# A change to a kernel

A Trainium2 kernel in raw Bass. Each change is traced through the code before it is run; then its result is given, and at the end why.

## The inputs

The reference program's inputs, by name, type and shape:

~~~text
x: float32 [6250, 512]
src: int32 [100000]
dst: int32 [100000]
L0_gnn_W_src: float32 [512, 512]
L0_gnn_b_src: float32 [512]
L0_gnn_W_dst: float32 [512, 512]
L0_gnn_b_dst: float32 [512]
L0_gnn_W_val: float32 [512, 512]
L0_gnn_b_val: float32 [512]
L0_gnn_attn_l: float32 [8, 64]
L0_gnn_attn_r: float32 [8, 64]
L0_ffn_Wr: float32 [512, 8]
L0_ffn_br: float32 [8]
L0_ffn_W1: float32 [8, 512, 256]
L0_ffn_b1: float32 [8, 256]
L0_ffn_W2: float32 [8, 256, 512]
L0_ffn_b2: float32 [8, 512]
~~~

## The kernel

This version passes the check below. Parts that the changes do not touch are left out, as marked.

~~~python
from contextlib import ExitStack
import concourse.bass as bass
from concourse import mybir
F32 = mybir.dt.float32
BF16 = mybir.dt.bfloat16
I32 = mybir.dt.int32
ALU = mybir.AluOpType
ACT = mybir.ActivationFunctionType
AX_X = mybir.AxisListType.X
RMAX = bass.bass_isa.ReduceOp.max
P = 128
N = 6250
E = 100000
D = 512
KC = D // P
H = 8
HD = D // H
NT = -(-N // P)
NLAST = N - (NT - 1) * P
ET = 784
EPAD = ET * P
# ... lines 22 to 30 stand in the diff
NX = 8
HID = 256
FT = NT + NX - 1
XROW = D + 2
# ... lines 35 to 41 stand in the diff
    def __call__(self, ins):
        ins.then_inc(self.sem, 1)
        self.n, self.made = self.n + 1, self.made + 1
        self.eng.wait_ge(self.sem, self.n)
def wait(eng, sem, value):
    if not isinstance(value, int) or value > 0:
        eng.wait_ge(sem, value)
def looped(eng, chain, first, last, body):
    per, base, before = (chain.per, chain.n, chain.made) if chain else (0, 0, 0)
    with eng.Fori(first, last) as k:
        if chain:
            chain.n = base + (k - first) * per
        body(k)
    if chain:
        assert chain.made - before == per
        chain.n = base + (last - first) * per
# ... lines 58 to 61 left out
        before = chain.made if chain else 0
# ... lines 63 to 73 left out
def carry_wait(dve, c):
    dve.tensor_scalar(c.junk[:, 0:1], c.junk[:, 1:2], 1.0, None, ALU.mult)
def tensors(nc, ctx, tag):
    sb = lambda name, shape, dt=F32: ctx.enter_context(nc.sbuf_tensor(f"{tag}_{name}", shape, dt))
    ps = lambda name, shape, dt=F32: ctx.enter_context(nc.psum_tensor(f"{tag}_ps_{name}", shape, dt))
    sem = lambda name: ctx.enter_context(nc.semaphore(f"{tag}_{name}"))
    return sb, ps, sem
def constants(nc, c):
    with ExitStack() as ctx:
# ... lines 83 to 86 left out
        def _(pool):
            pool.iota(c.lane_i[:, :], pattern=[[1, P]], base=0, channel_multiplier=0).then_inc(made, 1)
            pool.iota(c.part_i[:, :], pattern=[[0, 1]], base=0, channel_multiplier=1).then_inc(made, 1)
            pool.iota(c.step_i[:, :], pattern=[[P, SCH]], base=0, channel_multiplier=1).then_inc(made, 1)
            pool.iota(c.count_i[:, :], pattern=[[1, STEPS + 1]], base=0, channel_multiplier=0).then_inc(made, 1)
        @block.vector
        def _(dve):
# ... lines 94 to 102 left out
            link(dve.tensor_copy(c.part[:, :], c.part_i[:, :]))
            dve.tensor_scalar(c.ident[:, :], c.lane[:, :], c.part[:, 0:1], None, ALU.is_equal)
            dve.tensor_scalar(c.upper[:, :], c.lane[:, :], c.part[:, 0:1], None, ALU.is_gt)
def node_phase(nc, c, x, W_src, b_src, W_dst, b_dst, W_val, b_val, attn_l, attn_r, table):
    with ExitStack() as ctx:
        sb, ps, sem = tensors(nc, ctx, "nod")
# ... lines 109 to 121 left out
        row = sb("row", [P, 2, ROW])
        ps_t = [ps(f"t{i}", [P, D]) for i in range(2)]
        ps_v = [ps(f"v{i}", [P, D]) for i in range(2)]
        ps_e = [ps(f"e{i}", [P, 2 * H]) for i in range(2)]
        weights_in, weights_ready = sem("weights_in"), sem("weights_ready")
# ... lines 127 to 134 left out
        def _(sp):
# ... lines 136 to 138 left out
            for i, a in enumerate((attn_l, attn_r)):
                sp.dma_start(attn[:, i], a.rearrange("(o h) f -> o (h f)", o=1).broadcast_to([P, D])).then_inc(weights_in, 16)
            for i, b in enumerate((b_val, b_src, b_dst)):
                sp.dma_start(bias[:, i], b.rearrange("(o n) -> o n", o=1).broadcast_to([P, D])).then_inc(weights_in, 16)
            def load(i, r):
                wait(sp, xn_ready, i - 3)
                n = NLAST if isinstance(i, int) and i == NT - 1 else P
                sp.dma_start(xt[0:n, r], x[bass.ds(i * P, n), :]).then_inc(x_in[r], 16)
            def store(i, s):
                sp.wait_ge(row_ready, i + 1)
                sp.dma_start(table[bass.ds(i * P, P), :], row[:, s]).then_inc(row_out[s], 16)
# ... lines 150 to 159 left out
        def _(dve):
            link = Chain(dve, ordered)
            dve.wait_ge(weights_in, 16 * 8)
            for i in range(2):
                for k in range(KC):
                    link(dve.tensor_tensor(wlog[:, i, k], wlog[:, i, k], attn[:, i], ALU.mult))
                link(dve.tensor_tensor(bias[:, 1 + i], bias[:, 1 + i], attn[:, i], ALU.mult))
                for k in range(KC):
                    link(dve.tensor_reduce(wel[:, k, i], wlog[:, i, k].rearrange("p (h f) -> p h f", h=H), AX_X, ALU.add))
                ins = dve.tensor_reduce(bel[:, i], bias[:, 1 + i].rearrange("p (h f) -> p h f", h=H), AX_X, ALU.add)
                link(ins)
            dve.engine_nop().then_inc(weights_ready, 1)
            def normalise(i, r, turn):
                s = r % 2
                dve.wait_ge(x_in[r], 16 * (turn + 1))
# ... lines 175 to 180 left out
                wait(dve, transposed, i - 1)
                dve.tensor_scalar(xn[:, s], xt[:, r], mv[:, s, 0:1], rstd[:, s], ALU.subtract, ALU.mult).then_inc(xn_ready, 1)
            def evacuate(i, s, turn):
                dve.wait_ge(projected, i + 1)
                wait(dve, row_out[s], 16 * turn)
                link(dve.tensor_tensor(c.logit[:, bass.ds(i * 2 * H, 2 * H)], ps_e[s][:, :],
                                       bel[:, :, :].rearrange("p a h -> p (a h)"), ALU.add))
                dve.tensor_scalar(row[:, s, D:ROW], c.logit[:, bass.ds(i * 2 * H, H)], 1.0, None, ALU.mult)
                dve.tensor_tensor(row[:, s, 0:D], ps_v[s][:, :], bias[:, 0], ALU.add).then_inc(row_ready, 1)
            normalise(0, 0, 0)
            normalise(1, 1, 0)
            def step(i, r, k):
                if exists(i + 2):
                    normalise(i + 2, (r + 2) % 4, k + (r + 2) // 4)
                evacuate(i, r % 2, 2 * k + r // 2)
            tiles(dve, link, NT, 4, step)
        @block.scalar
        def _(act):
# ... lines 199 to 201 left out
            def copy(i, s):
                act.wait_ge(transposed, i + 1)
                wait(act, projected, i - 1)
# ... lines 205 to 215 left out
        def _(pe):
            def transpose(i, s):
                pe.wait_ge(xn_ready, i + 1)
                wait(pe, copied, i - 1)
                for k in range(KC):
                    ins = pe.transpose(ps_t[s][:, k * P:(k + 1) * P], xn[:, s, k * P:(k + 1) * P], c.ident[:, :])
                ins.then_inc(transposed, 1)
            def project(i, s):
                pe.wait_ge(copied, i + 1)
                wait(pe, row_ready, i - 1)
                for k in range(KC):
                    pe.matmul(ps_v[s][:, :], xT[:, s, k * P:(k + 1) * P], wval[:, k], start=k == 0, stop=k == KC - 1)
                for k in range(KC):
                    ins = pe.matmul(ps_e[s][:, :], xT[:, s, k * P:(k + 1) * P],
                                    wel[:, k].rearrange("p a h -> p (a h)"), start=k == 0, stop=k == KC - 1)
                ins.then_inc(projected, 1)
            pe.wait_ge(weights_ready, 1)
# ... lines 233 to 238 left out
def edge_phase(nc, c, src, dst, src_pad, dst_pad):
    with ExitStack() as ctx:
        sb, ps, sem = tensors(nc, ctx, "edg")
        pad = sb("pad", [1, 2, EPAD - E], I32)
        dst_i = sb("dst_i", [P, ET], I32)
# ... lines 244 to 246 left out
        last_i = sb("last_i", [P, NT], I32)
        last = sb("last", [P, NT])
        lcol_i = sb("lcol_i", [NT, 1], I32)
        lcol = sb("lcol", [NT, 1])
        block_of = sb("block_of", [P, SCH, 1])
        tile_f = sb("tile_f", [P, SCH])
        tile_i = sb("tile_i", [P, SCH], I32)
        rows_i = sb("rows_i", [P, 2, SCH, P], I32)
# ... lines 255 to 264 stand in the diff
        z2 = sb("z2", [P, NT, H])
        rest = sb("rest", [P, NT * 2 * H])
        ps_c = ps("c", [P, NT])
        ps_l = ps("l", [NT, 1])
        ps_b = ps("b", [1, 2, 512])
        ps_r = [ps(f"r{i}", [P, P]) for i in range(2)]
        pads_ready, padded, dst_in = sem("pads_ready"), sem("padded"), sem("dst_in")
        counted, summed, tiles_ready = sem("counted"), sem("summed"), sem("tiles_ready")
# ... lines 273 to 278 left out
        def _(sp):
            sp.dma_start(src_pad[0:E].rearrange("(a b) -> a b", b=800), src.rearrange("(a b) -> a b", b=800)).then_inc(padded, 16)
            sp.dma_start(dst_pad[0:E].rearrange("(a b) -> a b", b=800), dst.rearrange("(a b) -> a b", b=800)).then_inc(padded, 16)
            sp.wait_ge(pads_ready, 2)
            sp.dma_start(src_pad[E:EPAD].rearrange("(o n) -> o n", o=1), pad[:, 0]).then_inc(padded, 16)
            sp.dma_start(dst_pad[E:EPAD].rearrange("(o n) -> o n", o=1), pad[:, 1]).then_inc(padded, 16)
            sp.wait_ge(padded, 64)
            sp.dma_start(dst_i[:, :], dst_pad.rearrange("(p n) -> p n", p=P)).then_inc(dst_in, 16)
        @block.gpsimd
# ... lines 288 to 294 stand in the diff
            pool.wait_ge(tiles_ready, 1)
            for which, pad_rows in enumerate((src_pad, dst_pad)):
                for ch in range(SCH):
                    pool.indirect_dma_start(
                        out=rows_i[:, which, ch], out_offset=None, in_=pad_rows.rearrange("(t e) -> t e", e=P),
                        in_offset=bass.IndirectOffsetOnAxis(ap=tile_i[:, ch:ch + 1], axis=0)).then_inc(rows_in, 16)
            pool.wait_ge(rows_in, 16 * 2 * SCH)
        @block.vector
        def _(dve):
            link = Chain(dve, ordered)
            el = c.logit[:, :].rearrange("p (t a h) -> p t a h", a=2, h=H)
            link(dve.tensor_reduce(top[:, 0], el[:, :, 0].rearrange("p t h -> p h t"), AX_X, ALU.max))
# ... lines 307 to 314 stand in the diff
                end = float(P * (b + 1)) if b < NT - 1 else float(2 * FAR)
                link(dve.tensor_scalar(scratch[:, :], dst_f[:, :], end, 0.0, ALU.is_lt, ALU.add, accum_out=below[:, b]))
            dve.engine_nop().then_inc(counted, 1)
            dve.wait_ge(summed, 1)
            for n, ints, out, add in ((ps_c[:, :], last_i[:, :], last[:, :], c.count[:, 0:NT]),
                                      (ps_l[:, :], lcol_i[:, :], lcol[:, :], c.part[0:NT, 0:1])):
                link(dve.tensor_scalar(out, n, -1.0, 0.0, ALU.add, ALU.max))
                link(dve.tensor_copy(ints, out))
                link(dve.tensor_scalar(ints, ints, 7, None, ALU.arith_shift_right))
                link(dve.tensor_copy(out, ints))
                link(dve.tensor_tensor(out, out, add, ALU.add))
            for ch in range(SCH):
                link(dve.tensor_scalar(scratch[:, 0:NT], last[:, :], c.step[:, ch:ch + 1], 0.0, ALU.is_lt, ALU.add,
                                       accum_out=block_of[:, ch]))
            link(dve.tensor_tensor(tile_f[:, :], c.step[:, :], block_of[:, :, 0], ALU.subtract))
            link(dve.tensor_scalar(tile_f[:, :], tile_f[:, :], float(ET - 1), None, ALU.min))
            dve.tensor_copy(tile_i[:, :], tile_f[:, :]).then_inc(tiles_ready, 1)
            dve.tensor_scalar(passed[:, :], c.count[0:NT, :], lcol[:, 0:1], None, ALU.is_gt).then_inc(passed_ready, 1)
            dve.wait_ge(brow_done, 1)
            link(dve.tensor_copy(brow[:, 0:512], ps_b[:, 0, :]))
# ... lines 335 to 346 stand in the diff
            link(dve.scalar_tensor_tensor(shift, z[:, :, :], NEG_SLOPE, z[:, :, :], ALU.mult, ALU.max))
            link(dve.tensor_copy(rest[:, :], c.logit[:, :]))
            rests = rest[:, :].rearrange("p (t l) -> p t l", t=NT)
            parts = c.logit3[:, 0:NT * 6 * H].rearrange("p (t a l) -> p t a l", t=NT, a=3)
            dve.memset(c.logit3[:, NT * 6 * H:], 0.0)
            for part in range(3):
                link(dve.tensor_copy(parts[:, :, part], rests))
                if part < 2:
                    link(dve.tensor_tensor(rests, rests, parts[:, :, part], ALU.subtract))
            dve.wait_ge(rows_in, 16 * 2 * SCH)
            link(dve.tensor_copy(rows_f[:, :, :, :], rows_i[:, :, :, :]))
            link(dve.tensor_scalar(block_of[:, :, :], block_of[:, :, :], float(P), None, ALU.mult))
            for ch in range(SCH):
                ins = dve.tensor_scalar(rows_f[:, 1, ch], rows_f[:, 1, ch], block_of[:, ch], None, ALU.subtract)
            link(ins)
            dve.engine_nop().then_inc(rows_ready, 1)
            for n in range(2 * SCH):
                dve.wait_ge(turned, n + 1)
                out = c.step_src if n < SCH else c.step_dst
                ch = n % SCH
                dve.tensor_copy(out[:, ch * P:(ch + 1) * P], ps_r[n % 2][:, :]).then_inc(kept, 1)
        @block.tensor
        def _(pe):
            pe.wait_ge(counted, 1)
            pe.matmul(ps_c[:, :], c.ones[:, :], below[:, :, 0], start=True, stop=True)
            pe.matmul(ps_l[:, :], below[:, :, 0], c.ones[:, 0:1], start=True, stop=True).then_inc(summed, 1)
            pe.wait_ge(passed_ready, 1)
            pe.matmul(ps_b[:, 0, :], c.ones[0:NT, 0:1], passed[:, 0:512], start=True, stop=True)
            pe.matmul(ps_b[:, 1, 0:STEPS + 1 - 512], c.ones[0:NT, 0:1], passed[:, 512:STEPS + 1],
                      start=True, stop=True).then_inc(brow_done, 1)
            pe.wait_ge(rows_ready, 1)
            for n in range(2 * SCH):
                wait(pe, kept, n - 1)
                pe.transpose(ps_r[n % 2][:, :], rows_f[:, n // SCH, n % SCH], c.ident[:, :]).then_inc(turned, 1)
def message_phase(nc, c, table, sums):
    with ExitStack() as ctx:
        sb, ps, sem = tensors(nc, ctx, "msg")
        index = sb("index", [P, Q, G], I32)
        rows = sb("rows", [P, Q, G, ROW])
        lane16 = sb("lane16", [P, P], BF16)
        ident16 = sb("ident16", [P, P], BF16)
        hot16 = sb("hot16", [P, Q, G, P], BF16)
# ... lines 389 to 404 stand in the diff
        hot_ready, hot_turned, hot_copied = sem("hot_ready"), sem("hot_turned"), sem("hot_copied")
        er_ready, logits_ready, weights_ready = sem("er_ready"), sem("logits_ready"), sem("weights_ready")
        messages_ready, summed = sem("messages_ready"), sem("summed")
        widened, staged, first_part, parts_ready = sem("widened"), sem("staged"), sem("first_part"), sem("parts_ready")
        block_done, block_read, out_free = sem("block_done"), sem("block_read"), sem("out_free")
        block_out = [sem(f"block_out{i}") for i in range(2)]
        ordered, filled = sem("ordered"), sem("filled")
        block = ctx.enter_context(nc.Block())
        @block.sync
        def _(sp):
            sp.sem_inc(out_free, 2)
            def store(b, s, turn):
                sp.wait_ge(block_read, b + 1)
                sp.dma_start(sums[bass.ds(b * P, P), :], out[:, s * SUM:(s + 1) * SUM]).then_inc(block_out[s], 16)
                sp.wait_ge(block_out[s], 16 * (turn + 1))
# ... lines 420 to 425 left out
        def _(pool):
            pool.memset(junk[:, :], 0.0).then_inc(filled, 1)
            pool.wait_ge(filled, 1)
            def gather(g, q):
                pool.wait_ge(indexed, g + 1)
                pool.tensor_tensor(junk[:, q:q + 1], junk[:, Q:Q + 1], junk[:, Q:Q + 1], ALU.add).then_inc(filled, 1)
                for j in range(G):
                    pool.indirect_dma_start(
                        out=rows[:, q, j], out_offset=None, in_=table,
                        in_offset=bass.IndirectOffsetOnAxis(ap=index[:, q, j:j + 1], axis=0)).then_inc(gathered[q], 16)
            def one_pass(k):
                for q in range(Q):
# ... lines 438 to 444 stand in the diff
            dve.tensor_copy(ident16[:, :], c.ident[:, :])
            link(dve.tensor_copy(lane16[:, :], c.lane[:, :]))
            def hots(g, q):
                wait(dve, summed, g - Q + 1)
# ... lines 449 to 465 stand in the diff
                dve.tensor_tensor(parts[:, :, 2], less[:, b], parts[:, :, 1], ALU.subtract).then_inc(parts_ready, 1)
            def messages(g, q, b):
                dve.wait_ge(weights_ready, g + 1)
# ... lines 469 to 501 stand in the diff
                act.copy(hot[:, q], hot16[:, q]).then_inc(widened, 1)
            def copy_turned(g, b):
# ... lines 504 to 519 stand in the diff
            blocks_read = act.alloc_register("blocks_read")
# ... lines 521 to 530 stand in the diff
                            half = act.snap((b & 1) * SUM)
                            act.copy(out[:, bass.ds(half, D)], ps_sum[:, :])
                            act.copy(out[:, bass.ds(half + D, 3 * H)], ps_den[:, :]).then_inc(block_read, 1)
                            act.reg_add(blocks_read, blocks_read, 1)
                        with act.Else():
# ... lines 536 to 557 stand in the diff
        def _(pe):
            def turn(g, q, b):
                pe.wait_ge(hot_ready, g + 1)
                wait(pe, hot_copied, g - 1)
# ... lines 562 to 593 stand in the diff
                            if j == G - 1:
# ... lines 595 to 619 stand in the diff
    with ExitStack() as ctx:
        sb, ps, sem = tensors(nc, ctx, "upd")
        wr = sb("wr", [P, KC, NX])
        brb = sb("brb", [P, NX])
        agg = sb("agg", [P, 4, SUM])
        xt = sb("xt", [P, 4, D])
        den = sb("den", [P, 2, H])
        rst = sb("rst", [P, 2, D])
# ... lines 628 to 633 left out
        ps_t = [ps(f"t{i}", [P, D]) for i in range(2)]
        ps_r = [ps(f"r{i}", [P, NX]) for i in range(2)]
# ... lines 636 to 644 left out
        def _(sp):
            sp.dma_start(wr[:, :, :], Wr.rearrange("(k p) n -> p k n", p=P)).then_inc(weights_in, 16)
            sp.dma_start(brb[:, :], br.rearrange("(o n) -> o n", o=1).broadcast_to([P, NX])).then_inc(weights_in, 16)
            def load(i, r):
                wait(sp, added, i - 3)
                n = NLAST if isinstance(i, int) and i == NT - 1 else P
                sp.dma_start(agg[:, r], sums[bass.ds(i * P, P), :]).then_inc(tile_in[r], 16)
                sp.dma_start(xt[0:n, r], x[bass.ds(i * P, n), :]).then_inc(tile_in[r], 16)
            def store(i, s):
                sp.wait_ge(xn_ready, i + 1)
                sp.dma_start(x1_rows[bass.ds(i * P, P), :], row[:, s]).then_inc(row_out[s], 16)
# ... lines 656 to 665 left out
        def _(dve):
            link = Chain(dve, ordered)
            dve.wait_ge(weights_in, 32)
            def update(i, r, k):
                s, turn = r % 2, 2 * k + r // 2
                dve.wait_ge(tile_in[r], 32 * (k + 1))
                link(dve.tensor_reduce(den[:, s], agg[:, r, D:SUM].rearrange("p (a h) -> p h a", a=3), AX_X, ALU.add))
                link(dve.tensor_scalar(den[:, s], den[:, s], 1e-16, None, ALU.max))
                link(dve.reciprocal(den[:, s], den[:, s]))
                link(dve.tensor_tensor(rst[:, s].rearrange("p (h f) -> p h f", h=H),
                                       agg[:, r, 0:D].rearrange("p (h f) -> p h f", h=H),
                                       den[:, s].unsqueeze(2).broadcast_to([P, H, HD]), ALU.mult))
                wait(dve, row_out[s], 16 * turn)
                dve.tensor_tensor(row[:, s, 0:D], xt[:, r], rst[:, s], ALU.add).then_inc(added, 1)
# ... lines 680 to 683 left out
            def normalise(i, s):
# ... lines 685 to 687 left out
                wait(dve, transposed, i - 1)
                dve.tensor_scalar(xn[:, s], row[:, s, 0:D], mv[:, s, 0:1], row[:, s, D + 1:XROW],
                                  ALU.subtract, ALU.mult).then_inc(xn_ready, 1)
            def keep_routes(i, s):
                dve.wait_ge(routed, i + 1)
                dve.tensor_tensor(c.route[:, bass.ds(i * NX, NX)], ps_r[s][:, :], brb[:, :], ALU.add).then_inc(routes_read, 1)
# ... lines 694 to 704 left out
        def _(act):
# ... lines 706 to 708 left out
            def copy(i, s):
                act.wait_ge(transposed, i + 1)
                wait(act, routed, i - 1)
# ... lines 712 to 722 left out
        def _(pe):
            def transpose(i, s):
                pe.wait_ge(xn_ready, i + 1)
                wait(pe, copied, i - 1)
                for k in range(KC):
                    ins = pe.transpose(ps_t[s][:, k * P:(k + 1) * P], xn[:, s, k * P:(k + 1) * P], c.ident[:, :])
                ins.then_inc(transposed, 1)
            def route(i, s):
                pe.wait_ge(copied, i + 1)
                wait(pe, routes_read, i - 1)
                for k in range(KC):
                    ins = pe.matmul(ps_r[s][:, :], xT[:, s, k * P:(k + 1) * P], wr[:, k], start=k == 0, stop=k == KC - 1)
                ins.then_inc(routed, 1)
# ... lines 736 to 742 left out
def route_phase(nc, c):
    with ExitStack() as ctx:
        sb, ps, sem = tensors(nc, ctx, "rou")
# ... lines 746 to 753 left out
        tiles_i = sb("tiles_i", [P, NX], I32)
        cum = sb("cum", [P, NX])
        base = sb("base", [P, NX])
        slot = sb("slot", [P, NT])
        slot_i = sb("slot_i", [P, NT], I32)
        expert_f = sb("expert_f", [1, FT])
        node_i = sb("node_i", [P, NT], I32)
        node1 = sb("node1", [P, NT])
        row_i = sb("row_i", [P, NT], I32)
# ... lines 763 to 767 left out
        ps_in = ps("in", [P, NT * NX])
        ps_tot = ps("tot", [P, NT * NX])
        ps_list = ps("list", [P, FT])
# ... lines 771 to 774 left out
        def _(pool):
            pool.iota(node_i[:, :], pattern=[[P, NT]], base=1, channel_multiplier=1).then_inc(made, 1)
        @block.vector
        def _(dve):
# ... lines 779 to 781 left out
            dve.tensor_scalar(beyond[:, :], c.part[:, :], float(NLAST), None, ALU.is_ge)
            link(dve.tensor_scalar(rank8[:, :], c.lane[:, 0:NX], -1.0, float(NX), ALU.mult, ALU.add))
            link(dve.tensor_reduce(best[:, :], route, AX_X, ALU.max))
            link(dve.tensor_tensor(score[:, :, :], route, best[:, :].unsqueeze(2).broadcast_to([P, NT, NX]), ALU.is_equal))
            ranks = rank8[:, :].unsqueeze(1).broadcast_to([P, NT, NX])
            link(dve.tensor_tensor(score[:, :, :], score[:, :, :], ranks, ALU.mult))
            link(dve.tensor_reduce(best[:, :], score[:, :, :], AX_X, ALU.max))
            link(dve.tensor_tensor(chosen[:, :, :], ranks, best[:, :].unsqueeze(2).broadcast_to([P, NT, NX]), ALU.is_equal))
# ... lines 790 to 793 left out
            for e in range(NX):
                link(dve.tensor_tensor_scan(upto[:, :, e], tot[:, :, e], zeros[:, :], 0.0, ALU.add, ALU.add))
            link(dve.tensor_scalar(tiles[:, :], upto[:, NT - 1], float(P - 1), None, ALU.add))
# ... lines 797 to 799 left out
            link(dve.tensor_tensor_scan(cum[:, :], tiles[:, :], zeros[:, 0:NX], 0.0, ALU.add, ALU.add))
            link(dve.tensor_tensor(base[:, :], cum[:, :], tiles[:, :], ALU.subtract))
            link(dve.tensor_scalar(base[:, :], base[:, :], float(P), None, ALU.mult))
            link(dve.tensor_tensor(upto[:, :, :], upto[:, :, :], tot, ALU.subtract))
            link(dve.tensor_tensor(upto[:, :, :], upto[:, :, :], ps_in[:, :].rearrange("p (t e) -> p t e", e=NX), ALU.add))
            link(dve.tensor_tensor(upto[:, :, :], upto[:, :, :], base[:, :].unsqueeze(1).broadcast_to([P, NT, NX]), ALU.add))
            link(dve.tensor_tensor(upto[:, :, :], upto[:, :, :], chosen[:, :, :], ALU.mult))
            link(dve.tensor_reduce(slot[:, :], upto[:, :, :], AX_X, ALU.add))
            link(dve.tensor_scalar(beyond[:, :], beyond[:, :], float(FAR), None, ALU.mult))
            link(dve.tensor_tensor(slot[:, NT - 1:NT], slot[:, NT - 1:NT], beyond[:, :], ALU.add))
# ... lines 810 to 816 left out
            for t in range(NT):
                wait(dve, listed, t - 1)
                dve.tensor_scalar(value[:, t % 2], c.count[:, 0:FT], tile_of[:, t:t + 1], node1[:, t:t + 1],
                                  ALU.is_equal, ALU.mult)
                dve.tensor_scalar(place[:, t % 2], c.lane[:, :], row_of[:, t:t + 1], None, ALU.is_equal).then_inc(placed, 1)
            link(dve.memset(expert_f[:, :], 0.0))
            for e in range(NX):
                link(dve.scalar_tensor_tensor(expert_f[:, :], c.count[0:1, 0:FT], cum[0:1, e:e + 1], expert_f[:, :],
                                              ALU.is_ge, ALU.add))
            link(dve.tensor_scalar(expert_f[:, :], expert_f[:, :], float(NX - 1), None, ALU.min))
            link(dve.tensor_copy(c.expert[:, :], expert_f[:, :]))
            dve.wait_ge(listed, NT)
            link(dve.tensor_scalar(listed_f[:, 0], ps_list[:, :], 0.0, float(NT * P), ALU.is_equal, ALU.mult))
            link(dve.scalar_tensor_tensor(listed_f[:, 1], ps_list[:, :], -1.0, listed_f[:, 0], ALU.add, ALU.add))
# ... lines 831 to 840 left out
def ffn_phase(nc, c, x1_rows, W1, b1, W2, b2, y):
    R = 8
    HC = HID // P
    with ExitStack() as ctx:
        sb, ps, sem = tensors(nc, ctx, "ffn")
# ... lines 846 to 849 left out
        rows = sb("rows", [P, R, XROW])
# ... lines 851 to 855 left out
        ps_x = [ps(f"x{i}", [P, D]) for i in range(2)]
        ps_h = ps("h", [P, 2, HID])
        ps_t = ps("t", [P, 2, HID])
        ps_y = [ps(f"y{i}", [P, D]) for i in range(2)]
# ... lines 860 to 867 left out
        def _(sp):
            sp.dma_start(b1b[:, :], b1.rearrange("(o e) n -> o (e n)", o=1).broadcast_to([P, NX * HID])).then_inc(w_in, 16)
            sp.dma_start(b2b[:, :], b2.rearrange("(o e) n -> o (e n)", o=1).broadcast_to([P, NX * D])).then_inc(w_in, 16)
# ... lines 871 to 874 left out
        def _(pool):
            def gather(t):
                if t >= R:
                    pool.wait_ge(y_ready, t - R + 1)
                pool.indirect_dma_start(out=rows[:, t % R], out_offset=None, in_=x1_rows,
                                        in_offset=bass.IndirectOffsetOnAxis(ap=c.nodes[:, t:t + 1], axis=0)).then_inc(gathered[t % R], 16)
            for t in range(R):
                gather(t)
            for t in range(FT):
                pool.wait_ge(y_ready, t + 1)
                pool.indirect_dma_start(out=y, out_offset=bass.IndirectOffsetOnAxis(ap=c.nodes[:, t:t + 1], axis=0),
                                        in_=yo[:, t % 2], in_offset=None, bounds_check=N - 1,
                                        oob_is_err=False).then_inc(y_out[t % 2], 16)
                if t + R < FT:
                    gather(t + R)
# ... lines 890 to 892 left out
        def _(dve):
            link = Chain(dve, ordered)
            def normalise(t, r, turn):
                dve.wait_ge(gathered[r], 16 * (turn + 1))
                wait(dve, x_turned, t - 1)
                dve.tensor_scalar(xn[:, r % 2], rows[:, r, 0:D], rows[:, r, D:D + 1], rows[:, r, D + 1:XROW],
                                  ALU.subtract, ALU.mult).then_inc(xn_ready, 1)
            def hidden(t, s, e):
                dve.wait_ge(h_done, t + 1)
                wait(dve, h_turned, t - 1)
                dve.tensor_tensor(h[:, s], ps_h[:, s], b1b[:, bass.ds(e * HID, HID)], ALU.add).then_inc(h_ready, 1)
            def result(t, r, e, turn):
                s = r % 2
                dve.wait_ge(y_done, t + 1)
                wait(dve, y_out[s], 16 * turn)
                link(dve.tensor_tensor(yo[:, s], ps_y[s][:, :], b2b[:, bass.ds(e * D, D)], ALU.add))
                dve.tensor_tensor(yo[:, s], yo[:, s], rows[:, r, 0:D], ALU.add).then_inc(y_ready, 1)
            def expert(t):
                return dve.value_load(c.expert[0:1, bass.ds(t, 1)], min_val=0, max_val=NX - 1)
# ... lines 912 to 916 left out
            def step(t, r, k):
# ... lines 918 to 922 left out
                if exists(t + 1):
                    following = expert(t + 1)
                    hidden(t + 1, (r + 1) % 2, following)
                    if r < R - 1:
                        ahead[r + 1] = following
# ... lines 928 to 930 left out
        def _(act):
            def copy(t, s):
                act.wait_ge(x_turned, t + 1)
                wait(act, h_done, t - 1)
                act.copy(xT[:, s], ps_x[s][:, :]).then_inc(xT_ready, 1)
            def relu(t, s):
                act.wait_ge(h_turned, t + 1)
                wait(act, y_done, t - 1)
# ... lines 939 to 947 left out
        def _(pe):
            def turn_x(t, s):
                pe.wait_ge(xn_ready, t + 1)
                wait(pe, xT_ready, t - 1)
                for k in range(KC):
                    ins = pe.transpose(ps_x[s][:, k * P:(k + 1) * P], xn[:, s, k * P:(k + 1) * P], c.ident[:, :])
                ins.then_inc(x_turned, 1)
            def first(t, s, e):
                pe.wait_ge(xT_ready, t + 1)
                wait(pe, h_ready, t - 1)
                for k in range(KC):
                    ins = pe.matmul(ps_h[:, s], xT[:, s, k * P:(k + 1) * P], w1[:, k, bass.ds(e * HID, HID)],
                                    start=k == 0, stop=k == KC - 1)
                ins.then_inc(h_done, 1)
            def turn_h(t, s):
                pe.wait_ge(h_ready, t + 1)
                wait(pe, hT_ready, t - 1)
                for k in range(HC):
                    ins = pe.transpose(ps_t[:, s, k * P:(k + 1) * P], h[:, s, k * P:(k + 1) * P], c.ident[:, :])
                ins.then_inc(h_turned, 1)
            def second(t, s, e):
                pe.wait_ge(hT_ready, t + 1)
                wait(pe, y_ready, t - 1)
                for k in range(HC):
                    ins = pe.matmul(ps_y[s][:, :], hT[:, s, k * P:(k + 1) * P], w2[:, k, bass.ds(e * D, D)],
                                    start=k == 0, stop=k == HC - 1)
                ins.then_inc(y_done, 1)
            def expert(t):
                return pe.value_load(c.expert[0:1, bass.ds(t, 1)], min_val=0, max_val=NX - 1)
# ... lines 977 to 981 left out
            def step(t, r, k):
# ... lines 983 to 988 left out
                if exists(t + 1):
                    following = expert(t + 1)
                    first(t + 1, (r + 1) % 2, following)
                    if r < R - 1:
                        ahead[r + 1] = following
                second(t, r % 2, e)
            tiles(pe, None, FT, R, step)
class Shared:
    def __init__(self, nc, ctx):
        sb = lambda name, shape, dt=F32: ctx.enter_context(nc.sbuf_tensor(name, shape, dt))
        self.lane_i = sb("lane_i", [P, P], I32)
        self.part_i = sb("part_i", [P, 1], I32)
        self.step_i = sb("step_i", [P, SCH], I32)
        self.count_i = sb("count_i", [P, STEPS + 1], I32)
        self.lane = sb("lane", [P, P])
        self.part = sb("part", [P, 1])
        self.step = sb("step", [P, SCH])
        self.count = sb("count", [P, STEPS + 1])
        self.ones = sb("ones", [P, P])
        self.zeros_bf = sb("zeros_bf", [P, D], BF16)
        self.junk = sb("junk", [1, 2])
        self.eps = sb("eps", [P, 1])
        self.ident = sb("ident", [P, P])
        self.upper = sb("upper", [P, P])
        self.logit = sb("logit", [P, NT * 2 * H])
# ... lines 1014 to 1020 stand in the diff
def gnn_ffn(nc, x, src, dst, W_src, b_src, W_dst, b_dst, W_val, b_val, attn_l, attn_r, Wr, br, W1, b1, W2, b2, y):
    table = nc.dram_tensor("node_table", (NT * P, ROW), F32).ap()
    src_pad = nc.dram_tensor("src_pad", (EPAD,), I32).ap()
    dst_pad = nc.dram_tensor("dst_pad", (EPAD,), I32).ap()
    sums = nc.dram_tensor("sums", (NT * P, SUM), F32).ap()
    x1_rows = nc.dram_tensor("x1_rows", (NT * P, XROW), F32).ap()
    with ExitStack() as ctx:
        c = Shared(nc, ctx)
# ... lines 1029 to 1050 left out
~~~

## The check

Each version is built for the chip and then run in the instruction-level simulator with its race detector on. The run must end, and the outputs must be finite and agree with the reference within bounds. A version can fail by a data race, a semaphore race, a deadlock, NaN or inf, wrong values, a read of memory that it has not written, or a refusal by the build. The simulator fills memory that was never written with NaN and refuses most reads of bytes that still belong to an earlier tile.

## Change 1, to the kernel above

~~~diff
--- before.py
+++ after.py
@@ -22,9 +22,12 @@
 STEPS = ET + NT - 1
 G = 4
 NG = STEPS // G
-Q = 4
-PASS = G * Q
-NPASS = STEPS // PASS
+Q = 8
+WG = 4
+WORD = WG * G
+NWORD = STEPS // WORD
+NPASS = NG // Q
+S = 4
 SCH = 7
 ROW = D + H
 SUM = D + 3 * H
@@ -35,7 +38,7 @@
 NEG_SLOPE = 0.2
 LN_EPS = 1e-5
 FAR = 1 << 20
-assert STEPS == NPASS * PASS and SCH * P >= STEPS + 2 * G and EPAD >= E
+assert STEPS == NWORD * WORD and NG == NPASS * Q and SCH * P >= STEPS + Q * G and EPAD >= E
 class Chain:
     def __init__(self, eng, sem):
         self.eng, self.sem, self.n, self.made = eng, sem, 0, 0
@@ -255,10 +258,9 @@
         rows_f = sb("rows_f", [P, 2, SCH, P])
         passed = sb("passed", [NT, STEPS + 1])
         brow = sb("brow", [1, STEPS + 1])
-        bits = sb("bits", [1, 1, PASS])
-        bits_i = sb("bits_i", [1, PASS], I32)
-        flag = sb("flag", [1, NPASS, PASS])
-        word = sb("word", [1, NPASS])
+        bits = sb("bits", [1, 1, WORD])
+        flag = sb("flag", [1, NWORD, WORD])
+        word = sb("word", [1, NWORD])
         top = sb("top", [P, 2, H])
         gtop = sb("gtop", [P, 2, H])
         z = sb("z", [P, NT, H])
@@ -288,7 +290,6 @@
         def _(pool):
             pool.memset(pad[:, 0], 0).then_inc(pads_ready, 1)
             pool.memset(pad[:, 1], FAR).then_inc(pads_ready, 1)
-            pool.iota(bits_i[:, :], pattern=[[0, PASS]], base=0, channel_multiplier=0)
             pool.wait_ge(tops_ready, 2)
             pool.partition_all_reduce(gtop[:, :, :].rearrange("p a h -> p (a h)"),
                                       top[:, :, :].rearrange("p a h -> p (a h)"), P, RMAX).then_inc(tops_all, 1)
@@ -307,8 +308,8 @@
             link(dve.tensor_scalar(z[:, :, :], el[:, :, 0], -1.0, None, ALU.mult))
             dve.tensor_reduce(top[:, 1], z[:, :, :].rearrange("p t h -> p h t"), AX_X, ALU.max).then_inc(tops_ready, 2)
             dve.wait_ge(tops_ready, 2)
-            for j in range(PASS):
-                dve.memset(bits[:, :, j:j + 1], float(64 << j))
+            for j in range(WORD):
+                dve.memset(bits[:, :, j:j + 1], float(1 << j))
             dve.wait_ge(dst_in, 16)
             link(dve.tensor_copy(dst_f[:, :], dst_i[:, :]))
             for b in range(NT):
@@ -335,12 +336,10 @@
             link(dve.tensor_copy(brow[:, 512:STEPS + 1], ps_b[:, 1, 0:STEPS + 1 - 512]))
             flags = flag[:, :, :].rearrange("o a b -> o (a b)")
             link(dve.tensor_tensor(flags, brow[:, 1:STEPS + 1], brow[:, 0:STEPS], ALU.subtract))
-            link(dve.tensor_tensor(flag[:, :, :], flag[:, :, :], bits[:, :, :].broadcast_to([1, NPASS, PASS]), ALU.mult))
+            link(dve.tensor_tensor(flag[:, :, :], flag[:, :, :], bits[:, :, :].broadcast_to([1, NWORD, WORD]), ALU.mult))
             link(dve.tensor_reduce(word[:, :], flag[:, :, :], AX_X, ALU.add))
-            link(dve.tensor_tensor(word[:, :], word[:, :],
-                                   brow[:, 0:STEPS].rearrange("o (a b) -> o a b", b=PASS)[:, :, 0], ALU.add))
-            dve.memset(c.control[:, NPASS:NPASS + 1], 0)
-            link(dve.tensor_copy(c.control[:, 0:NPASS], word[:, :]))
+            dve.memset(c.control[:, NWORD:], 0)
+            link(dve.tensor_copy(c.control[:, 0:NWORD], word[:, :]))
             dve.wait_ge(tops_all, 1)
             shift = el[:, :, 0]
             link(dve.tensor_tensor(z[:, :, :], el[:, :, 1], gtop[:, 0:1].broadcast_to([P, NT, H]), ALU.add))
@@ -389,16 +388,16 @@
         hot = sb("hot", [P, Q, G, P])
         stage = sb("stage", [P, 2, G, 3, 2 * H], BF16)
         hotT = sb("hotT", [P, 2, G, P], BF16)
-        z = sb("z", [P, 2, G, H])
-        z2 = sb("z2", [P, 2, G, H])
-        weight = sb("weight", [P, 2, G, H])
-        weight3 = sb("weight3", [P, 2, G, 3, H], BF16)
-        less = sb("less", [P, 2, G, H])
+        z = sb("z", [P, S, G, H])
+        z2 = sb("z2", [P, S, G, H])
+        weight = sb("weight", [P, S, G, H])
+        weight3 = sb("weight3", [P, S, G, 3, H], BF16)
+        less = sb("less", [P, S, G, H])
         message = sb("message", [P, 2, G, D])
         out = sb("out", [P, 2 * SUM])
         junk = sb("junk", [1, Q + 1])
         ps_hot = [ps(f"hot{i}", [P, G, P], BF16) for i in range(2)]
-        ps_er = [ps(f"er{i}", [P, G, 2 * H]) for i in range(2)]
+        ps_er = ps("er", [P, S, G, 2 * H])
         ps_sum = ps("sum", [P, D])
         ps_den = ps("den", [P, 3 * H])
         indexed, gathered = sem("indexed"), [sem(f"gathered{q}") for q in range(Q)]
@@ -438,7 +437,8 @@
                     gather(Q * k + q, q)
             one_pass(0)
             looped(pool, None, 1, NPASS, one_pass)
-            gather(NG, 0)
+            for g in range(NG, NG + 2):
+                gather(g, g % Q)
         @block.vector
         def _(dve):
             link = Chain(dve, ordered)
@@ -449,17 +449,18 @@
                 for j in range(G):
                     ins = dve.tensor_scalar(hot16[:, q, j], lane16[:, :], c.step_dst[:, bass.ds(g * G + j, 1)], None, ALU.is_equal)
                 ins.then_inc(hot_ready, 1)
-            def logits(g, q, b, turn):
+            def logits(g, q, turn):
                 dve.wait_ge(er_ready, g + 1)
                 dve.wait_ge(gathered[q], 16 * G * (turn + 1))
-                wait(dve, weights_ready, g - 1)
-                link(dve.tensor_tensor(z[:, b], rows[:, q, :, D:ROW], ps_er[b][:, :, H:], ALU.add))
+                wait(dve, weights_ready, g - S + 1)
+                b = q % S
+                link(dve.tensor_tensor(z[:, b], rows[:, q, :, D:ROW], ps_er[:, b, :, H:], ALU.add))
                 link(dve.scalar_tensor_tensor(z[:, b], z[:, b], NEG_SLOPE, z[:, b], ALU.mult, ALU.max))
-                link(dve.tensor_tensor(z[:, b], z[:, b], ps_er[b][:, :, 0:H], ALU.subtract))
+                link(dve.tensor_tensor(z[:, b], z[:, b], ps_er[:, b, :, 0:H], ALU.subtract))
                 dve.tensor_scalar(z2[:, b], z[:, b], 0.0, None, ALU.min).then_inc(logits_ready, 1)
             def split(g, b):
                 dve.wait_ge(first_part, g + 1)
-                wait(dve, summed, g - 1)
+                wait(dve, summed, g - S + 1)
                 parts = weight3[:, b]
                 dve.tensor_tensor(parts[:, :, 1], weight[:, b], parts[:, :, 0], ALU.subtract)
                 link(dve.tensor_tensor(less[:, b], weight[:, b], parts[:, :, 0], ALU.subtract))
@@ -469,33 +470,34 @@
                 wait(dve, summed, g - 1)
                 dve.tensor_tensor(message[:, b].rearrange("p g (h f) -> p g h f", h=H),
                                   rows[:, q, :, 0:D].rearrange("p g (h f) -> p g h f", h=H),
-                                  weight[:, b].unsqueeze(3).broadcast_to([P, G, H, HD]), ALU.mult).then_inc(messages_ready, 1)
+                                  weight[:, q % S].unsqueeze(3).broadcast_to([P, G, H, HD]), ALU.mult).then_inc(messages_ready, 1)
             def indices(g, q):
                 wait(dve, messages_ready, g - Q + 1)
                 wait(dve, filled, g - Q + 2 if not isinstance(g, int) or g >= Q else 0)
                 dve.tensor_scalar(index[:, q], c.step_src[:, bass.ds(g * G, G)], 0.0, None, ALU.add).then_inc(indexed, 1)
             for g in range(Q):
                 indices(g, g)
-            for g in range(3):
+            for g in range(6):
                 hots(g, g)
-            logits(0, 0, 0, 0)
+            logits(0, 0, 0)
+            logits(1, 1, 0)
             split(0, 0)
             def one_pass(k):
                 for q in range(Q):
                     g = Q * k + q
                     messages(g, q, q % 2)
                     indices(g + Q, q)
-                    logits(g + 1, (q + 1) % Q, (q + 1) % 2, k + (q + 1) // Q)
-                    hots(g + 3, (q + 3) % Q)
-                    split(g + 1, (q + 1) % 2)
+                    logits(g + 2, (q + 2) % Q, k + (q + 2) // Q)
+                    hots(g + 6, (q + 6) % Q)
+                    split(g + 1, (q + 1) % S)
             made = link.made
             one_pass(0)
             link.per = link.made - made
             looped(dve, link, 1, NPASS, one_pass)
         @block.scalar
         def _(act):
-            def control(k):
-                return act.value_load(c.control[0:1, bass.ds(k, 1)], min_val=0, max_val=(1 << 22) - 1)
+            def control(w):
+                return act.value_load(c.control[0:1, bass.ds(w, 1)], min_val=0, max_val=(1 << WORD) - 1)
             def widen(g, q):
                 act.wait_ge(hot_ready, g + 1)
                 wait(act, summed, g - Q + 1)
@@ -504,16 +506,16 @@
                 act.wait_ge(hot_turned, g + 1)
                 wait(act, er_ready, g - 1)
                 act.copy(hotT[:, b], ps_hot[b][:, :, :]).then_inc(hot_copied, 1)
-            def stage_blocks(g, b, word, q):
+            def stage_blocks(g, b, word, w):
                 wait(act, er_ready, g - 1)
                 for j in range(G):
                     at = act.snap(row_at).with_bounds(min_val=0, max_val=NT * 6 * H)
                     ins = act.copy(stage[:, b, j].rearrange("p a l -> p (a l)"), c.logit3[:, bass.ds(at, 6 * H)])
-                    act.reg_add(row_at, row_at, ((word >> (6 + q * G + j)) & 1) * (6 * H))
+                    act.reg_add(row_at, row_at, ((word >> (w * G + j)) & 1) * (6 * H))
                 ins.then_inc(staged, 1)
             def exp(g, b):
                 act.wait_ge(logits_ready, g + 1)
-                wait(act, summed, g - 1)
+                wait(act, summed, g - S + 1)
                 act.activation(weight[:, b], z2[:, b], ACT.Exp).then_inc(weights_ready, 1)
                 act.wait_ge(weights_ready, g + 1)
                 act.copy(weight3[:, b, :, 0], weight[:, b]).then_inc(first_part, 1)
@@ -521,10 +523,10 @@
             act.reg_mov(blocks_read, 0)
             row_at = act.alloc_register("row_at")
             act.reg_mov(row_at, 0)
-            def evacuate(word, q):
-                with act.If(((word >> (6 + q * G)) & (2 ** G - 1)) != 0):
-                    for s in range(q * G, q * G + G):
-                        with act.If(((word >> (6 + s)) & 1) == 1):
+            def evacuate(word, w):
+                with act.If(((word >> (w * G)) & (2 ** G - 1)) != 0):
+                    for s in range(w * G, w * G + G):
+                        with act.If(((word >> s) & 1) == 1):
                             b = act.snap(blocks_read)
                             act.wait_ge(block_done, b + 1)
                             act.wait_ge(out_free, b + 1)
@@ -536,22 +538,22 @@
                             pass
                 with act.Else():
                     pass
-            word = control(0)
-            for g in range(3):
+            words = [control(0), control(1)]
+            for g in range(5):
                 widen(g, g)
                 copy_turned(g, g % 2)
-                stage_blocks(g, g % 2, word, g)
+                stage_blocks(g, g % 2, words[g // WG], g % WG)
             exp(0, 0)
+            exp(1, 1)
             def one_pass(k):
-                word = control(k)
-                following = control(k + 1)
+                words = [control(Q // WG * k + w) for w in range(Q // WG + 2)]
                 for q in range(Q):
                     g = Q * k + q
-                    exp(g + 1, (q + 1) % 2)
-                    evacuate(word, q)
-                    widen(g + 3, (q + 3) % Q)
-                    copy_turned(g + 3, (q + 1) % 2)
-                    stage_blocks(g + 3, (q + 1) % 2, word if q == 0 else following, (q + 3) % Q)
+                    exp(g + 2, (q + 2) % S)
+                    widen(g + 5, (q + 5) % Q)
+                    evacuate(words[q // WG], q % WG)
+                    copy_turned(g + 5, (q + 1) % 2)
+                    stage_blocks(g + 5, (q + 1) % 2, words[(q + 5) // WG], (q + 5) % WG)
             one_pass(0)
             looped(act, None, 1, NPASS, one_pass)
         @block.tensor
@@ -562,32 +564,33 @@
                 for j in range(G):
                     ins = pe.transpose(ps_hot[b][:, j], hot16[:, q, j], ident16[:, :])
                 ins.then_inc(hot_turned, 1)
-            def spread(g, b):
+            def spread(g, b, e):
                 pe.wait_ge(hot_copied, g + 1)
                 pe.wait_ge(staged, g + 1)
-                wait(pe, logits_ready, g - 1)
+                wait(pe, logits_ready, g - S + 1)
                 for j in range(G):
                     for part in range(3):
-                        ins = pe.matmul(ps_er[b][:, j], hotT[:, b, j], stage[:, b, j, part], start=part == 0, stop=part == 2)
+                        ins = pe.matmul(ps_er[:, e, j], hotT[:, b, j], stage[:, b, j, part], start=part == 0, stop=part == 2)
                 ins.then_inc(er_ready, 1)
             def open_block():
                 pe.matmul(ps_sum[:, :], c.zeros_bf[:, 0:P], c.zeros_bf[:, :], start=True, stop=True, skip_group_check=True)
                 return pe.matmul(ps_den[:, :], c.zeros_bf[:, 0:P], c.zeros_bf[:, 0:3 * H], start=True, stop=True,
                                  skip_group_check=True)
-            def step_products(q, b, j):
-                pe.matmul(ps_sum[:, :], hot[:, q, j], message[:, b, j], start=False, stop=True, skip_group_check=True)
-                return pe.matmul(ps_den[:, :], hot16[:, q, j], weight3[:, b, j].rearrange("p a h -> p (a h)"),
+            def step_products(q, j):
+                pe.matmul(ps_sum[:, :], hot[:, q, j], message[:, q % 2, j], start=False, stop=True, skip_group_check=True)
+                return pe.matmul(ps_den[:, :], hot16[:, q, j], weight3[:, q % S, j].rearrange("p a h -> p (a h)"),
                                  start=False, stop=True, skip_group_check=True)
             blocks_summed = pe.alloc_register("blocks_summed")
             pe.reg_mov(blocks_summed, 0)
-            def accumulate(g, q, b, word):
+            def accumulate(g, q):
                 pe.wait_ge(widened, g + 1)
                 pe.wait_ge(parts_ready, g + 1)
                 pe.wait_ge(messages_ready, g + 1)
-                with pe.If(((word >> (6 + q * G)) & (2 ** G - 1)) != 0):
+                word = pe.snap(word_now)
+                with pe.If(((word >> (q % WG * G)) & (2 ** G - 1)) != 0):
                     for j in range(G):
-                        with pe.If(((word >> (6 + q * G + j)) & 1) == 1):
-                            step_products(q, b, j).then_inc(block_done, 1)
+                        with pe.If(((word >> (q % WG * G + j)) & 1) == 1):
+                            step_products(q, j).then_inc(block_done, 1)
                             n = pe.snap(blocks_summed)
                             pe.wait_ge(block_read, n + 1)
                             ins = open_block()
@@ -595,25 +598,30 @@
                                 ins.then_inc(summed, 1)
                             pe.reg_add(blocks_summed, blocks_summed, 1)
                         with pe.Else():
-                            ins = step_products(q, b, j)
+                            ins = step_products(q, j)
                             if j == G - 1:
                                 ins.then_inc(summed, 1)
                 with pe.Else():
                     for j in range(G):
-                        ins = step_products(q, b, j)
+                        ins = step_products(q, j)
                     ins.then_inc(summed, 1)
+            def load_word(w):
+                pe.reg_mov(word_now, pe.value_load(c.control[0:1, bass.ds(w, 1)], min_val=0, max_val=(1 << WORD) - 1))
+            word_now = pe.alloc_register("word_now")
+            load_word(0)
             open_block()
-            for g in range(2):
-                turn(g, g, g)
-                spread(g, g)
-            turn(2, 2, 0)
+            for g in range(S):
+                turn(g, g, g % 2)
+                spread(g, g % 2, g)
+            turn(S, S, S % 2)
             def one_pass(k):
-                word = pe.value_load(c.control[0:1, bass.ds(k, 1)], min_val=0, max_val=(1 << 22) - 1)
                 for q in range(Q):
                     g = Q * k + q
-                    accumulate(g, q, q % 2, word)
-                    spread(g + 2, q % 2)
-                    turn(g + 3, (q + 3) % Q, (q + 1) % 2)
+                    accumulate(g, q)
+                    if q % WG == WG - 1:
+                        load_word(Q // WG * k + q // WG + 1)
+                    spread(g + S, q % 2, q % S)
+                    turn(g + S + 1, (q + S + 1) % Q, (q + S + 1) % 2)
             one_pass(0)
             looped(pe, None, 1, NPASS, one_pass)
 def node_update_phase(nc, c, x, sums, x1_rows, Wr, br):
@@ -1014,7 +1022,7 @@
         self.logit3 = sb("logit3", [P, (NT + 1) * 3 * 2 * H], BF16)
         self.step_src = sb("step_src", [P, SCH * P], I32)
         self.step_dst = sb("step_dst", [P, SCH * P])
-        self.control = sb("control", [1, NPASS + 1], I32)
+        self.control = sb("control", [1, NWORD + 2], I32)
         self.route = sb("route", [P, NT * NX])
         self.nodes = sb("nodes", [P, FT], I32)
         self.expert = sb("expert", [1, FT], I32)
~~~

### Trace

1. Hunks in order.
 - Constants: Q 4→8, WG=4, WORD=16, NWORD, NPASS=NG//Q, S=4, and the assert.
 - Edge phase: `bits_i` and its iota go; `bits`, `flag` and `word` take WORD and NWORD; bit weights go from `64 << j` to `1 << j`; the block count is no longer added to `word`; `c.control[:, NWORD:]` is zeroed.
 - Message buffers: `z`, `z2`, `weight`, `weight3`, `less` get S slots. The pair of tensors `ps_er` becomes one, `[P, S, G, 2 * H]`.
 - Pool: two tail gathers.
 - DVE: `logits` runs two groups ahead, `hots` six.
 - ACT: `exp` two ahead, `widen`/`copy_turned`/`stage_blocks` five; `evacuate` moves after `widen`; four control words per pass.
 - PE: `spread` four ahead, `turn` five; the control word sits in register `word_now`.
 - Shared: `control` becomes `[1, NWORD + 2]`.

2. Constants. NT=49 and STEPS=784+48=832, so NG=208, NWORD=52, NPASS=26. Then 52·16=832, 26·8=208, and SCH·P=896 ≥ 832+32=864. The assert holds.

3. Control words. A word is at most 65535, exact in fp32. The dropped low six bits held the starting block, but ACT follows its row with `row_at`, and every shift drops its `6 +`. ACT reads `2k + w`, w in 0..3; at k=25 that is 50..53, inside 54. PE's `load_word` reaches 50+1+1=52. Entries 52 and 53 come from `dve.memset(c.control[:, NWORD:], 0)`. In ACT, `words[(q + 5) // WG]` at q=7 is index 3, present. Each index has a writer.

4. PE's word. `load_word(0)` serves q=0..3; after q=3 word 2k+1 is loaded, after q=7 word 2k+2. `accumulate` snaps `word_now` and shifts by `q % WG * G`, at most 12, plus j. Groups 0, 5 and 207 get words 0, 1 and 51, which is right.

5. Tails. The last g is 207. DVE runs `logits(209)`, `hots(213)` (column 855 of 896) and `indices(215)` (column 863). Pool gathers 208 and 209 into slots 0 and 1, which `logits` awaits. PE reaches `spread(211)` and `turn(212)`; ACT stages through 212. Bits of words 52 and 53 are zero, so `row_at` stays at block 49, zeroed by `c.logit3[:, NT * 6 * H:]`. No tail wait lacks its increment.

6. Does the reordered steady state cycle? For g=10, PE `accumulate(10)` needs `messages_ready` 11, `parts_ready` 11 and `widened` 11. DVE's `messages(10)` needs `weights_ready` 11, from ACT pass 8, and `summed` 9. ACT before `evacuate(10)` needs `logits_ready` 13 and `summed` 9, then for `widen(15)` `hot_ready` 16 and `summed` 8. `logits(12)` needs `er_ready` 13, which PE gave in pass 8. `hots(15)` was DVE's pass 9, awaiting `summed` 8. `copy_turned(15)` needs `turn(15)`, behind `accumulate(10)`, but stands after `evacuate(10)`, so the block handshake can go on. Pool's `gather(18)` follows `indices(18)`, whose `filled` target is 12, given by gather 10. In the prologue `turn(4)` needs `hot_copied` 3 and `copy_turned(4)` follows; `exp(1)` needs `logits(1)`, issued before `split(0)`. No cycle appears.

7. Are the S slots protected? `exp(g)` overwriting `weight[g % 4]` waits `summed` ≥ g−3, so group g−4 has been accumulated, which also needed its messages and split. `logits(g)` overwriting `z2` waits `weights_ready` ≥ g−3, so `exp(g-4)` has read it. `weight3` is guarded by the same `summed` count. `stage`, `hotT` and `message` keep two slots with waits one group back. At Q=8 the `hot16` and `hot` waits are g−7. These close.

8. Space. `rows` is 8·4·520·4=66560 bytes per partition, `hot` 16384, `message` 16384, `hot16` 8192, the rest of the phase around 11 KB; with Shared near 28 KB the sum is about 146 KB, far below 208 KiB.

9. PSUM `ps_er`. One partition holds 4·4·16·4=1024 bytes, so the four slots of one tensor fit one 2 KiB bank; before, the two slots were separate tensors. Which accesses of different slots are ordered? At the start PE runs `spread(0, 0, 0)`, raising `er_ready` to 1, then `turn(1)` and `spread(1, 1, 1)`. The latter waits for `hot_copied` 2 and `staged` 2, and `wait(pe, logits_ready, g - S + 1)` is −2, no wait at all. DVE's `logits(0, 0, 0)` waits for `er_ready` 1 and group 0's gather, then reads `ps_er[:, 0]`. Nothing orders that read against PE's write of `ps_er[:, 1]`.

10. Does the steady state order them by another route? At g=10 PE's `spread(14)` writes slot 2. It follows `accumulate(10)`, hence `messages(10)`, and on DVE that follows `logits(11)`. Its `hot_copied` 15 comes from ACT pass 9, after `exp(11)`, which again proves only `logits(11)`. Its own wait is `logits_ready` 11. Meanwhile DVE, after `messages(10)`, runs `logits(12)`, reading slot 0; its waits (`er_ready` 13, `weights_ready` 9, gather 12) are met independently. Thus `spread(14)` and `logits(12)` are unordered in every pass, on one bank and all four quadrants.

11. Is a different slot enough? The bytes differ, and the four-group wait guards same-slot reuse: `spread(14)` has `logits(10)` behind it. But the Trainium skill's PSUM page says a TensorE write and a VectorE read in the same bank and quadrant collide even at disjoint columns, and that PSUM must be guarded by bank. No printed wait gives that. Within TensorE itself, each `start` clears bits over finished slots only, so accumulation is unaffected.

12. Forecast. Words, tails, slots and queue order close. The merged `ps_er` does not: from group 1's spread on, PE's writes and DVE's reads share a bank with nothing between them. A detector working by bank should report it; only one comparing bytes would let it through. A PSUM bank conflict is expected.

Verdict before the run: it fails with a data race (chance of passing: 24 in 100).

### Result

The version failed with a data race.

~~~text
PsumBankConflict: PSUM bank conflict (core 0): DVE READ(msg_ps_er) and the earlier PE WRITE(msg_ps_er) both use PSUM bank 2, partitions 0-31, and nothing orders them: the earlier instruction is PE instruction #672 and engine DVE is only synchronized with PE instructions through #624.
Prior Instruction I-6004 :  PE Matmult out=[dt.float32@msg_ps_er_set+240:[[256, 128], [1, 16]]] in=[dt.bfloat16@msg_stage_set+368:[[384, 128], [1, 16]], dt.bfloat16@msg_hotT_set+896:[[1024, 128], [1, 128]]] start_tensor_calc=False stop_tensor_calc=True tile_size=(128, 128) tile_position=(0, 0)  update:S[msg_er_ready]++1
Current Instruction I-1615 : DVE TensorTensor wait:S[msg_gathered0]>=64 out=[dt.float32@msg_z_set:[[128, 128], [1, 32]]] in=[dt.float32@msg_rows_set+512:[[16640, 128], [520, 4], [1, 8]], dt.float32@msg_ps_er_set+8:[[256, 128], [16, 4], [1, 8]]] op=AluOpType.add  update:S[msg_ordered]++1
~~~

## Trying a fix

Step 9 found this fault. The PE write at `msg_ps_er` +240 is slot 3, j=3, of `spread(3, 1, 3)`; the DVE read at +8 is slot 0 in `logits(0, 0, 0)`. Both touch bank 2. Four slots need four separate banks, which keeps the lookahead.

~~~diff
--- before.py
+++ after.py
@@ -398,5 +398,5 @@
         junk = sb("junk", [1, Q + 1])
         ps_hot = [ps(f"hot{i}", [P, G, P], BF16) for i in range(2)]
-        ps_er = ps("er", [P, S, G, 2 * H])
+        ps_er = [ps(f"er{i}", [P, G, 2 * H]) for i in range(S)]
         ps_sum = ps("sum", [P, D])
         ps_den = ps("den", [P, 3 * H])
@@ -455,7 +455,7 @@
                 wait(dve, weights_ready, g - S + 1)
                 b = q % S
-                link(dve.tensor_tensor(z[:, b], rows[:, q, :, D:ROW], ps_er[:, b, :, H:], ALU.add))
+                link(dve.tensor_tensor(z[:, b], rows[:, q, :, D:ROW], ps_er[b][:, :, H:], ALU.add))
                 link(dve.scalar_tensor_tensor(z[:, b], z[:, b], NEG_SLOPE, z[:, b], ALU.mult, ALU.max))
-                link(dve.tensor_tensor(z[:, b], z[:, b], ps_er[:, b, :, 0:H], ALU.subtract))
+                link(dve.tensor_tensor(z[:, b], z[:, b], ps_er[b][:, :, 0:H], ALU.subtract))
                 dve.tensor_scalar(z2[:, b], z[:, b], 0.0, None, ALU.min).then_inc(logits_ready, 1)
             def split(g, b):
@@ -571,5 +571,5 @@
                 for j in range(G):
                     for part in range(3):
-                        ins = pe.matmul(ps_er[:, e, j], hotT[:, b, j], stage[:, b, j, part], start=part == 0, stop=part == 2)
+                        ins = pe.matmul(ps_er[e][:, j], hotT[:, b, j], stage[:, b, j, part], start=part == 0, stop=part == 2)
                 ins.then_inc(er_ready, 1)
             def open_block():
~~~

Each slot gets its own tensor, as the two slots had before, and reuse of one slot is closed by `wait(pe, logits_ready, g - S + 1)`. The count becomes two `ps_hot`, four `ps_er`, `ps_sum` and `ps_den`: all eight banks if each tensor takes one, which the reported bank 2 for the third tensor suggests. The risks are a PSUM allocation in a left-out line and a later fault that this early stop hid. Chance of passing: 88 in 100.

The patched version passed the check.

The pass confirms that four `ps_er` tensors fit beside the other four and that nothing the early stop hid fails the check. The patched version was not run on a chip. The patch cures the fault: a write to one slot and a read of another no longer share a bank, and no wait is added. It keeps the lookahead and gives up PSUM room, all eight banks if each tensor takes one.

## Why change 1 failed

The rule that decides the case is on the Trainium skill's PSUM page: accesses of different engines are guarded by bank and quadrant, not by address.

Before the change each slot had a tensor of its own, so different slots did not meet in a bank, and one-group waits covered the reuse of the same slot.

A chip would be harmed if the accesses overlapped: the page reports error 1004 and wrong data for colliding reads even at disjoint columns (not run here).

The trace in hindsight. The forecast was right. Steps 9 and 11 decided it: an empty wait at the start, and a rule that works by bank. One phrase is false, step 10's "in every pass": where group 10 closes a block, `accumulate(10)` waits for `block_read`, which ACT raises in `evacuate` after `exp(12)` and so after `logits(12)`, and `spread(14)` follows. That pair is unordered only where the group closes no block. Step 9 named the write of `ps_er[:, 1]`; the message prints a slot 3 write against the same read, one case of the same missing order. Step 10's pair otherwise recounts correctly but was not reached in the failing version. The result settles step 12's doubt whether the detector goes by bank or by bytes. The patched version keeps the lookahead and control words of steps 3 to 7, so in the simulator those close too.

To carry over. When per-slot PSUM tensors are merged into one so that more groups can be in flight, check that waits order TensorE's write of any slot with another engine's access to any other slot in the same bank and quadrant, or give the slots separate banks. The guard must be by bank and quadrant, not by bytes.
